# Two-layer batch-conditioned linear with LoRA first layer and selected second-layer weights

A Trainium2 kernel in raw Bass, and a series of changes to it. Each change is traced through the code, then its result is given.

The kernel sorts 32 batches on chip by weight id, in four groups of eight, so that the first two batches of every quad share one second-layer weight. The first layer uses a seven-product block scheme with LoRA terms, and the second layer multiplies its result by selected `w1` parts with an identity added. Sync loads `raw` slots in the order of `splits`, Pool forms sums and adds `eye_s`, Scalar writes high halves of operands and Vector low halves, and Tensor runs the list `blocks`. Accumulators go through `cb` into `ops` for the second layer and through `ost` to `out`. Counting semaphores order everything: `s_raw`, `s_pool`, `s_hi` and `s_lo` follow a split, `s_mm` counts finished blocks, and `s_ev0`, `s_ev1` and `s_out` release banks and staging slots.

## The inputs

The reference program's inputs, by name, type and shape:

~~~text
x: float32 [32, 128, 2048]
itok_B_1_7: int32 [32]
itok_B_1_14: int32 [32]
L0_cond_weight: float32 [2048, 2048]
L0_cond_bias: float32 [2048]
L0_cond_lora_a_weights: float32 [8, 16, 2048]
L0_cond_lora_b_weights: float32 [8, 2048, 16]
L0_cond_scaling_factors: float32 [8]
L1_cond_weight: float32 [16, 2048, 2048]
~~~

## The kernel

This version passes the check below.

~~~python
from contextlib import ExitStack
import concourse.bass as bass
from concourse import mybir
F32 = mybir.dt.float32
F32R = mybir.dt.float32r
I32 = mybir.dt.int32
ALU = mybir.AluOpType
P = 128
NB = 32
T = 16
HT = 8
G = 4
NG = 4
NQ = 8
NA = 8
RANK = 16
NW = 16
C1 = 4
NU = 8
K = 7
LORA_K = (2, 3, 5, 6)
NRAW = 8
NWS = 4
NOST = 4
LB0 = 3
IDS = 5 * NB + 3
STEP = 2048.0
WARM = 11
MM = 0.2267
LEAD = 8.0
SAVE_AFTER = 5
def plan_blocks():
    blocks = []
    held = []
    for g in range(NG):
        for k in range(K):
            if k in (2, 5):
                blocks.append(("LA", g, 1 if k == 2 else 3))
            late = []
            for o in range(HT):
                blocks.append(("W", g, k, o))
                if held:
                    blocks += held
                    held = []
                if k == 6:
                    late.append(("LB", g, k, o))
                    if o:
                        blocks.append(late.pop(0))
            if k in (0, 4):
                blocks.append(("LA", g, 0 if k == 0 else 2))
            held += late
        for h in range(2):
            for kc in range(C1):
                for u in range(NU):
                    for j in range(3):
                        blocks.append(("S", g, h, kc, u, j))
                        if held:
                            blocks += held
                            held = []
    return blocks
COST = {"W": 24 * MM, "LA": 16 * MM, "LB": 0.24}
LORA_COST = 0.24
def raws_of(kind, index):
    if kind == "W":
        g, k, o = index
        if g and k in (1, 4, 5, 6):
            return [("scratch", k, o)]
        return [[("w0", o, 0)],
                [("w0", o, 0), ("w0", o + HT, 0), ("w0", o + HT, 1)],
                [("w0", o, 1)],
                [("w0", o + HT, 1)],
                [("w0", o + HT, 0), ("w0", o, 0)],
                [("scratch", 1, o), ("w0", o, 1)],
                [("w0", o + HT, 0), ("w0", o + HT, 1)]][k]
    if kind == "XH":
        return [("x", 0, 0, index[1], 0)] if index[0] == 0 else []
    if kind == "X":
        g, k, b = index
        b11, b21, b12, b22 = (("x", g, h, b, i) for h in range(2) for i in range(2))
        return [[b11],
                [b12, b22, b11],
                [b21],
                [("t2", g, b), b21],
                [b12, b22],
                [b22],
                [b11, b12]][k]
    if kind == "LA":
        g, i = index
        if i == 3:
            return [("a0", g, 1, 0), ("a0", g, 1, 1)]
        return [("a0", g, i // 2, i % 2)]
    if kind == "BS":
        return [("bt",) + index]
    if kind == "S":
        return [("w1",) + index]
    return []
def saved(kind, index):
    return (kind == "W" and index[0] == 0 and index[1] in (1, 4, 5, 6)) or (kind == "X" and index[1] == 1)
def pool_steps(kind, index):
    if kind == "W":
        g, k, o = index
        steps = []
        if g == 0:
            steps = {1: ["sub"], 4: ["sub"], 5: ["sub"], 6: ["add"]}.get(k, [])
        if k in (0, 3) or (g == 0 and k in (4, 6)):
            steps = steps + ["eye"]
        return steps
    if kind == "X":
        return {1: ["sub", "add"], 3: ["sub"], 4: ["sub"], 6: ["sub"]}.get(index[1], [])
    if kind == "LA":
        return {2: ["neg"], 3: ["add"]}.get(index[1], [])
    if kind == "S":
        g, h, kc, u, j = index
        return ["eye2"] if u // 2 == kc else []
    return []
def program(nc, xt, a0, w0, w1, bt, bias, ids, half, scal, eye, out):
    blocks = plan_blocks()
    at = {b: n for n, b in enumerate(blocks)}
    ts, te, now = [], [], 0.0
    for b in blocks:
        ts.append(now)
        now += COST[b[0]] if b[0] != "S" else (12 if b[5] == 0 else 6) * MM
        now += LORA_COST if b[0] == "W" and b[2] in (2, 3, 5) else 0.0
        te.append(now)
    slots = [b for b in blocks if b[0] in ("W", "LA", "S")]
    slot_of = {b: n for n, b in enumerate(slots)}
    def slot_done(n):
        b = slots[n]
        return at[b[:5] + (2,)] if b[0] == "S" and b[5] == 1 else at[b]
    def half_of(g, k):
        return (g + k) % 2
    def unit_of(g, s):
        return (HT * ((g + 1) % 2) if s < HT else HT * (g % 2)) + s % HT
    def half_done(g, k):
        if k >= 2:
            return at["LA", g, (k - 2) // 2] if k in (2, 6) else at["W", g, k - 2, HT - 1]
        if g == 0:
            return None
        return at["S", g - 1, 1, C1 - 1, 3 if k == 0 else NU - 1, 2]
    def y_done(g, h, u):
        if h == 1:
            return at["S", g, 0, C1 - 1, u, 2]
        return at["W", g, 6 if u >= 4 else 5, HT - 1]
    splits = []
    for n, b in enumerate(slots):
        free = te[slot_done(n - NWS)] if n >= NWS else -100.0 + n
        splits.append((max(free + 0.2, ts[at[b]] - LEAD if n > 1 else -100), ts[at[b]], b[0], b[1:]))
    for g in range(NG):
        for k in range(K):
            n = half_done(g, k)
            need = ts[at["LA", g, 1 if k == 2 else 3] if k in (2, 5) else at["W", g, k, 0]]
            free = te[n] if n is not None else -42.0 + 42.0 * k
            for b in range(G):
                if g == k == 0:
                    splits += [(-42.0 + b, need, "XH", (0, b)), (-38.0 + b, need, "XH", (1, b))]
                    continue
                key = free + 0.3 + (need - free) * (b + 0.2) / 4.6
                splits.append((key, need, "X", (g, k, b)))
        for h in range(2):
            for u in range(NU):
                free, need = te[y_done(g, h, u)], ts[at["S", g, h, 0, u, 0]]
                if h == 1:
                    key = free + 3.0
                elif u < 4:
                    key = free + 4.0 + 9.0 * u
                else:
                    key = free + 1.5 + 3.0 * (u - 4)
                splits.append((key, need, "Y", (g, h, u)))
        for i, k in enumerate(LORA_K):
            for q in range(2):
                need = ts[at["W", g, k, 0]]
                splits.append((need - 16.0 + q, need, "BS", (g, i, q)))
    splits.sort()
    number = {(kind, *index): n for n, (_, _, kind, index) in enumerate(splits)}
    def x_split(g, k, part=1):
        if g == k == 0:
            return max(number["XH", part, b] for b in range(G))
        return max(number["X", g, k, b] for b in range(G))
    place, prior, landed, raws = [], [], [], {}
    owner = [None] * NRAW
    fills = [0] * NRAW
    saves, save_count = {}, [0] * NRAW
    pool_no, pool_total = {}, 0
    for n, (_, _, kind, index) in enumerate(splits):
        raws[n] = []
        for what in raws_of(kind, index):
            r = len(place)
            k = r % NRAW
            place.append(k)
            prior.append(owner[k])
            fills[k] += 16 * {"a0": G, "bt": 2}.get(what[0], 1)
            landed.append(fills[k])
            raws[n].append((r, what))
            owner[k] = r
        if saved(kind, index):
            save_count[raws[n][-1][0] % NRAW] += 16
            saves[n] = (raws[n][-1][0], save_count[raws[n][-1][0] % NRAW])
        for step, what in enumerate(pool_steps(kind, index)):
            pool_total += 1
            pool_no[n, step] = pool_total
    split_of = {}
    for n in raws:
        for i, (r, what) in enumerate(raws[n]):
            split_of[r] = (n, i, what)
    dadd_no = {number["W", 0, 1, o]: o + 1 for o in range(HT)}
    ev_no, count = {}, 0
    for g in range(NG):
        for k in range(1, K):
            for o in range(HT):
                for part in range(2 if k in (4, 6) else 1):
                    count += 1
                    ev_no[g, k, o, part] = count
    def out_no(g, h, kc, b):
        return ((g * 2 + h) * C1 + kc) * G + b
    with ExitStack() as ctx:
        def sb(name, shape, dt=F32):
            return ctx.enter_context(nc.sbuf_tensor(name, shape, dt))
        def sem(name):
            return ctx.enter_context(nc.semaphore(name))
        ops = sb("ops", [P, 2 * HT, 2, 512], F32R)
        cb = sb("cb", [P, 4, HT, 512])
        ws = sb("ws", [P, NWS, 2, 1024], F32R)
        raw = sb("raw", [P, NRAW, 1024])
        bs = sb("bs", [P, 2, 2, 1024], F32R)
        lows = sb("lows", [P, G * P], F32R)
        ost = sb("ost", [P, NOST, 512])
        eye_s = sb("eye_s", [P, P])
        bias_s = sb("bias_s", [P, T])
        sorted_f = sb("sorted_f", [P, NB])
        order_i = sb("order_i", [1, 5, NB], I32)
        mask = sb("mask", [P, NB])
        part_s = sb("part_s", [P, NB])
        half_s = sb("half_s", [P, NB])
        scal_s = sb("scal_s", [P, NA])
        first = cb[:, 3].rearrange("p o n -> p (o n)")
        wide = first[0:NB, 0:P]
        ids_i = first[0:NB, 128:128 + IDS].bitcast(I32)
        ids_f = first[0:NB, 384:384 + IDS]
        row_f, index_row = ids_f[:, 0:NB + 1], ids_f[:, NB + 1:2 * NB + 2]
        index_col, id14_col = ids_f[:, 2 * NB + 1:2 * NB + 2], ids_f[:, NB:NB + 1]
        id7_col = ids_f[:, 2 * NB + 2:2 * NB + 3]
        sides = ids_f[:, 2 * NB + 3:4 * NB + 3].rearrange("p (s n) -> p s n", s=2)
        places = ids_f[:, 4 * NB + 3:5 * NB + 3]
        near = first[0:NB, 640:704].rearrange("p (s n) -> p s n", s=2)
        base, pair, key = (first[0:NB, c:c + NB + 1] for c in (704, 740, 776))
        below, put, ones = (first[0:NB, c:c + NB] for c in (812, 844, 876))
        rank, odd_i = first[0:NB, 908:909], first[0:NB, 912:912 + NB + 1].bitcast(I32)
        bank = [ctx.enter_context(nc.psum_tensor(f"acc{i}", [P, 512], F32)) for i in range(8)]
        acca = bank[7]
        s_const = sem("s_const")
        s_eye = sem("s_eye")
        s_ids = sem("s_ids")
        s_ones = sem("s_ones")
        s_key = sem("s_key")
        s_count = sem("s_count")
        s_put = sem("s_put")
        s_order = sem("s_order")
        s_mask = sem("s_mask")
        s_first = [sem(f"s_first{b}") for b in range(G)]
        s_raw = [sem(f"s_raw{i}") for i in range(NRAW)]
        s_save = [sem(f"s_save{i}") for i in range(NRAW)]
        s_pool = sem("s_pool")
        s_dadd = sem("s_dadd")
        s_hi = sem("s_hi")
        s_lo = sem("s_lo")
        s_mm = sem("s_mm")
        s_ev0 = sem("s_ev0")
        s_v = sem("s_v")
        s_low = sem("s_low")
        s_ev1 = sem("s_ev1")
        s_out = [sem(f"s_out{i}") for i in range(NOST)]
        w0_sums = nc.dram_tensor("w0_sums", (4, HT, P, 1024), F32).ap()
        x_sums = nc.dram_tensor("x_sums", (NG, G, P, 1024), F32).ap()
        sum_of = {1: 0, 4: 1, 5: 2, 6: 3}
        def raw_tile(n, i):
            kind, index = splits[n][2:4]
            t = raw[:, place[raws[n][i][0]], :]
            if kind == "BS":
                return t[0:2 * RANK]
            return t[:, 0:512] if kind == "LA" else t
        def cube(g, h, u):
            return cb[:, 2 * h + u // 4, 2 * u % HT:2 * u % HT + 2, :]
        def bank_of(b):
            if b[0] in ("W", "LB"):
                _, g, k, o = b
                return bank[o % 4] if k == 6 else bank[4 + (HT * k + o) % 3]
            return None
        def l1_bank(h, kc, b):
            return bank[(0 if (h * C1 + kc) % 2 else 4) + b]
        scalar_tasks, vector_tasks, stores = [], [], []
        for n, (key_, _, kind, index) in enumerate(splits):
            scalar_tasks.append((key_, n, "hi", index))
            vector_tasks.append((key_ + 1.2, n, "lo", index))
            if n in dadd_no:
                vector_tasks.append((key_ - 0.5, n, "dadd", index))
        vector_tasks.append((20.0, 0, "mask", None))
        for g in range(NG):
            for i in range(2):
                vector_tasks.append((te[at["LA", g, 2 * i + 1]] + 0.2, 2 * g + i, "low", None))
            for o in range(HT):
                scalar_tasks.append((te[at["W", g, 0, o]] + 0.5, g * HT + o, "ev0", (g, 0, o, 0)))
                for k in range(1, K):
                    vector_tasks.append((te[at["W", g, k, o]] + 0.5, 0, "ev0", (g, k, o, 0)))
                    if k in (4, 6):
                        b = ("LB" if k == 6 else "W", g, k, o)
                        vector_tasks.append((te[at[b]] + 0.5, 1, "ev0", (g, k, o, 1)))
            for h in range(2):
                for kc in range(C1):
                    for b in range(G):
                        end = te[at["S", g, h, kc, NU - 1, max(0, b - 1)]]
                        i = out_no(g, h, kc, b)
                        scalar_tasks.append((end + 0.6, i, "ev1", (g, h, kc, b)))
                        stores.append((end + 3.0, i, (g, h, kc, b)))
        scalar_tasks.sort(key=lambda t: t[:2])
        vector_tasks.sort(key=lambda t: t[:2])
        stores.sort()
        def load_order(eng, what, q, first=0, last=G):
            top = (NB, NW, NA, 2)[what]
            lo, hi = (G * q + first, G * q + last) if what < 3 else (2 * q + 1, 2 * q + 2)
            _, values = nc.values_load_multi_w_load_instructions(
                order_i[0:1, what, lo:hi], engines=[eng.engine], min_val=0, max_val=top - 1)
            return values
        def load_flags(eng, what, top):
            _, values = nc.values_load_multi_w_load_instructions(
                order_i[0:1, what, 0:T], engines=[eng.engine], min_val=0, max_val=top)
            return values
        block = ctx.enter_context(nc.Block())
        @block.sync
        def _(eng):
            registers = {}
            def order(q, what):
                if (what, q) not in registers:
                    registers.pop((what, q - 4 if what == 0 else q - 2), None)
                    registers[what, q] = load_order(eng, what, q)
                return registers[what, q]
            eng.dma_start(ids_i, ids).then_inc(s_ids, 16)
            eng.dma_start(eye_s[:], eye).then_inc(s_eye, 16)
            def store(i, where):
                g, h, kc, b = where
                batch = order(2 * g + h, 0)[b]
                eng.wait_ge(s_ev1, i + 1)
                eng.dma_start(out[bass.ds(batch, 1), :, kc * 512:(kc + 1) * 512].rearrange("a p n -> (a p) n"),
                              ost[:, i % NOST, :]).then_inc(s_out[i % NOST], 16)
            def save(n):
                kind, index = splits[n][2:4]
                r, _ = saves[n]
                if n in dadd_no:
                    eng.wait_ge(s_dadd, dadd_no[n])
                else:
                    eng.wait_ge(s_pool, pool_no[n, len(pool_steps(kind, index)) - 1])
                dst = w0_sums[sum_of[index[1]], index[2]] if kind == "W" else x_sums[index[0], index[2]]
                eng.dma_start(dst, raw[:, place[r], :]).then_inc(s_save[place[r]], 16)
            stored, waiting, ordered, batches = 0, [], False, []
            for r in range(len(place)):
                n, i, what = split_of[r]
                while waiting and raws[waiting[0]][-1][0] + SAVE_AFTER <= r:
                    save(waiting.pop(0))
                if prior[r] is not None:
                    m, j, _ = split_of[prior[r]]
                    while stored < len(stores) and stores[stored][0] <= splits[m][0]:
                        store(*stores[stored][1:])
                        stored += 1
                    kind, index = splits[m][2:4]
                    if kind == "XH":
                        m = number["XH", 1, index[1]]
                    if j + 1 < len(raws[m]):
                        if m in dadd_no and j == 1:
                            eng.wait_ge(s_dadd, dadd_no[m])
                        else:
                            eng.wait_ge(s_pool, pool_no[m, j])
                    else:
                        eng.wait_ge(s_lo, m + 1)
                        if m in saves:
                            eng.wait_ge(s_save[place[r]], saves[m][1])
                if what[0] not in ("w0", "scratch", "t2") and not ordered:
                    ordered = True
                    eng.wait_ge(s_order, 1)
                dst, done = raw[:, place[r], :], s_raw[place[r]]
                if what[0] == "w0":
                    eng.dma_start(dst, w0[what[1], what[2]]).then_inc(done, 16)
                elif what[0] == "scratch":
                    eng.dma_start(dst, w0_sums[sum_of[what[1]], what[2]]).then_inc(done, 16)
                elif what[0] == "t2":
                    eng.dma_start(dst, x_sums[what[1], what[2]]).then_inc(done, 16)
                elif what[0] == "x" and splits[n][2] == "XH":
                    b = what[3]
                    batches.append(load_order(eng, 0, 0, b, b + 1)[0])
                    src = xt[bass.ds(batches[b], 1), 0].rearrange("a p n -> (a p) n")
                    eng.dma_start(dst[:, 0:512], src[:, 0:512]).then_inc(done, 16)
                    if b == G - 1:
                        for c in range(G):
                            src = xt[bass.ds(batches[c], 1), 0].rearrange("a p n -> (a p) n")
                            late = raw[:, place[raws[number["XH", 0, c]][0][0]], 512:1024]
                            eng.dma_start(late, src[:, 512:1024]).then_inc(s_first[c], 16)
                        registers[0, 0] = batches
                elif what[0] == "x":
                    _, g, h, b, ih = what
                    src = xt[bass.ds(order(2 * g + h, 0)[b], 1), ih].rearrange("a p n -> (a p) n")
                    eng.dma_start(dst, src).then_inc(done, 16)
                elif what[0] == "a0":
                    _, g, h, ih = what
                    for b in range(G):
                        src = a0[bass.ds(order(2 * g + h, 2)[b], 1), ih].rearrange("a p n -> (a p) n")
                        eng.dma_start(dst[:, P * b:P * b + P], src).then_inc(done, 16)
                elif what[0] == "bt":
                    _, g, k, q = what
                    h, oh = k // 2, k % 2
                    for b in range(2):
                        src = bt[bass.ds(order(2 * g + h, 2)[2 * q + b], 1), :, oh * 1024:(oh + 1) * 1024]
                        eng.dma_start(dst[RANK * b:RANK * (b + 1)], src.rearrange("a r n -> (a r) n"))\
                            .then_inc(done, 16)
                else:
                    _, g, h, kc, u, j = what
                    q = 2 * g + h
                    src = w1[bass.ds(order(q, 1)[j + (j > 0)], 1), kc, u].rearrange("a p n -> (a p) n")
                    cond = {"cond": order(q, 3)[0], "cond_hint": False} if j == 2 else {}
                    eng.dma_start(dst, src, **cond).then_inc(done, 16)
                if r == 14:
                    eng.dma_start(half_s[:], half).then_inc(s_const, 16)
                    eng.dma_start(scal_s[:], scal).then_inc(s_const, 16)
                    eng.dma_start(bias_s[:], bias).then_inc(s_const, 16)
                if n in saves and i + 1 == len(raws[n]):
                    waiting.append(n)
            for i in range(stored, len(stores)):
                store(*stores[i][1:])
            for k in range(NOST):
                eng.wait_ge(s_out[k], 16 * (NB * C1 // NOST))
        @block.gpsimd
        def _(eng):
            eng.memset(ones, 1.0).then_inc(s_ones, 1)
            eng.wait_ge(s_eye, 16)
            for n, (_, _, kind, index) in enumerate(splits):
                steps = pool_steps(kind, index)
                for i, step in enumerate(steps):
                    if step in ("sub", "add"):
                        for j in range(2):
                            if not (i and j == 0):
                                r = raws[n][i + j][0]
                                eng.wait_ge(s_raw[place[r]], landed[r])
                        if i:
                            eng.wait_ge(s_pool, pool_no[n, i - 1])
                        a, b = raw_tile(n, i), raw_tile(n, i + 1)
                        eng.tensor_tensor(b, b, a, ALU.subtract if step == "sub" else ALU.add).then_inc(s_pool, 1)
                        continue
                    r = raws[n][-1][0]
                    t = raw_tile(n, len(raws[n]) - 1)
                    if i:
                        eng.wait_ge(s_pool, pool_no[n, i - 1])
                    else:
                        eng.wait_ge(s_raw[place[r]], landed[r])
                    if step == "eye":
                        v = t[:, P * index[2]:P * index[2] + P]
                        eng.tensor_tensor(v, v, eye_s[:], ALU.add).then_inc(s_pool, 1)
                    elif step == "neg":
                        eng.tensor_scalar(t, t, -1.0, None, ALU.mult).then_inc(s_pool, 1)
                    else:
                        c = 2 * index[3] % 4
                        for s2 in range(2):
                            v = t[:, 512 * s2 + P * (c + s2):512 * s2 + P * (c + s2) + P]
                            ins = eng.tensor_tensor(v, v, eye_s[:], ALU.add)
                        ins.then_inc(s_pool, 1)
        def a_view(n):
            return ws[:, n % NWS, 0, :].rearrange("p (t n) -> p t n", t=HT)
        def split_views(n):
            kind, index = splits[n][2:4]
            if kind == "BS":
                g, i, q = index
                src, dst = raw_tile(n, 0), bs[:, i % 2, q, :]
                return [(src, dst[0:32]), (src, dst[32:64])], [(src, None, dst[96:128]), (src, dst[0:32], dst[64:96])]
            if kind == "Y":
                g, h, u = index
                k = unit_of(g, 2 * u)
                v, hi, lo = cube(g, h, u), ops[:, k:k + 2, 0, :], ops[:, k:k + 2, 1, :]
                return [(v, hi)], [(v, hi, lo)]
            if kind == "XH":
                part, b = index
                t = raw_tile(number["XH", 0, b], 0)[:, 512 * part:512 * part + 512]
                i = 4 * part
                v = t.rearrange("p (t n) -> p t n", t=4)
                hi, lo = (ops[:, i:i + 4, w, P * b:P * b + P] for w in range(2))
                return [(v, hi)], [(v, hi, lo)]
            t = raw_tile(n, len(raws[n]) - 1)
            if kind == "X":
                g, k, b = index
                i = HT * half_of(g, k)
                v = t.rearrange("p (t n) -> p t n", t=HT)
                hi, lo = (ops[:, i:i + HT, w, P * b:P * b + P] for w in range(2))
            elif kind == "LA":
                v = t.rearrange("p (b t r) -> p t b r", t=HT, r=RANK)
                dst = a_view(slot_of[(kind,) + index]).rearrange("p t (b r) -> p t b r", r=RANK)
                hi, lo = dst[:, :, 0:G], dst[:, :, G:2 * G]
            else:
                k = slot_of[(kind,) + index] % NWS
                v, hi, lo = t, ws[:, k, 0, :], ws[:, k, 1, :]
            return [(v, hi)], [(v, hi, lo)]
        @block.scalar
        def _(eng):
            for _, n, what, index in scalar_tasks:
                if what == "ev1":
                    g, h, kc, b = index
                    if n >= NOST:
                        eng.wait_ge(s_out[n % NOST], 16 * (n // NOST))
                    eng.wait_ge(s_mm, at["S", g, h, kc, NU - 1, max(0, b - 1)] + 1)
                    eng.copy(ost[:, n % NOST, :], l1_bank(h, kc, b)[:]).then_inc(s_ev1, 1)
                    continue
                if what == "ev0":
                    g, k, o, _ = index
                    if g:
                        eng.wait_ge(s_lo, number["Y", g - 1, 0, o // 2] + 1)
                    eng.wait_ge(s_mm, at["W", g, k, o] + 1)
                    eng.copy(cb[:, 0, o, :], bank_of(("W", g, k, o))[:]).then_inc(s_v, 1)
                    continue
                kind = splits[n][2]
                if n in dadd_no:
                    eng.wait_ge(s_dadd, dadd_no[n])
                elif pool_steps(kind, index):
                    eng.wait_ge(s_pool, pool_no[n, len(pool_steps(kind, index)) - 1])
                elif raws[n]:
                    r = raws[n][-1][0]
                    eng.wait_ge(s_raw[place[r]], landed[r])
                elif kind == "XH":
                    eng.wait_ge(s_first[index[1]], 16)
                if kind in ("W", "LA", "S"):
                    m = slot_of[(kind,) + index]
                    if m >= NWS:
                        eng.wait_ge(s_mm, slot_done(m - NWS) + 1)
                elif kind == "X":
                    m = half_done(*index[:2])
                    if m is not None:
                        eng.wait_ge(s_mm, m + 1)
                elif kind == "Y":
                    g, h, u = index
                    eng.wait_ge(s_mm, y_done(g, h, u) + 1)
                    final = ((g, 2, 2 * u + 1, 0), (g, 4, 2 * u - HT + 1, 1),
                             (g, 6, 2 * u + 1, 0), (g, 6, 2 * u - HT + 1, 1))[2 * h + u // 4]
                    eng.wait_ge(s_ev0, ev_no[final])
                elif kind == "BS":
                    g, i, q = index
                    if i >= 2:
                        eng.wait_ge(s_mm, at["W", g, LORA_K[i - 2], HT - 1] + 1)
                    elif g:
                        eng.wait_ge(s_mm, at["LB" if i else "W", g - 1, LORA_K[i + 2], HT - 1] + 1)
                for src, hi in split_views(n)[0]:
                    ins = eng.copy(hi, src)
                ins.then_inc(s_hi, 1)
        @block.vector
        def _(eng):
            eng.wait_ge(s_ids, 16)
            eng.tensor_copy(ids_f, ids_i).then_inc(s_key, 1)
            eng.wait_ge(s_key, 1)
            eng.scalar_tensor_tensor(out=near, in0=row_f[:, 0:NB].unsqueeze(1).to_broadcast([NB, 2, NB]),
                                     scalar=id14_col, in1=sides, op0=ALU.is_equal, op1=ALU.mult).then_inc(s_key, 1)
            eng.scalar_tensor_tensor(out=base, in0=row_f, scalar=float(NB), in1=index_row,
                                     op0=ALU.mult, op1=ALU.add).then_inc(s_key, 1)
            eng.wait_ge(s_count, 1)
            before, after = (acca[0:NB, c:c + NB + 1] for c in (0, NB + 1))
            eng.tensor_copy(odd_i, before).then_inc(s_key, 1)
            eng.wait_ge(s_key, 4)
            eng.tensor_scalar(odd_i, odd_i, 1, None, ALU.bitwise_and).then_inc(s_key, 1)
            eng.wait_ge(s_key, 5)
            eng.scalar_tensor_tensor(out=pair, in0=odd_i, scalar=STEP, in1=after,
                                     op0=ALU.mult, op1=ALU.add).then_inc(s_key, 1)
            eng.wait_ge(s_key, 6)
            eng.scalar_tensor_tensor(out=key, in0=pair, scalar=STEP, in1=base,
                                     op0=ALU.min, op1=ALU.subtract).then_inc(s_key, 1)
            eng.wait_ge(s_key, 7)
            eng.tensor_scalar(below, key[:, 0:NB], key[:, NB:NB + 1], None, ALU.is_gt).then_inc(s_key, 1)
            eng.wait_ge(s_key, 8)
            eng.tensor_reduce(rank, below, mybir.AxisListType.X, ALU.add).then_inc(s_key, 1)
            eng.wait_ge(s_key, 9)
            eng.tensor_scalar(put, places, rank[:, 0:1], None, ALU.is_equal).then_inc(s_key, 1)
            eng.tensor_copy(wide, id7_col.to_broadcast([NB, P])).then_inc(s_key, 1)
            eng.wait_ge(s_put, 1)
            eng.tensor_copy(order_i[:, 0:2, :].rearrange("p k b -> p (k b)"), acca[0:1, 128:128 + 2 * NB])\
                .then_inc(s_order, 1)
            eng.wait_ge(s_put, 2)
            eng.tensor_copy(sorted_f[:], bank[6][:, 0:NB]).then_inc(s_order, 1)
            eng.wait_ge(s_order, 2)
            eng.tensor_copy(order_i[:, 2, :], sorted_f[0:1]).then_inc(s_order, 1)
            pairs = order_i[:, 1, :].rearrange("p (q two) -> p q two", two=2)
            eng.tensor_tensor(order_i[:, 3, 0:T], pairs[:, :, 0], pairs[:, :, 1], ALU.not_equal)\
                .then_inc(s_order, 1)
            eng.wait_ge(s_order, 4)
            eng.tensor_scalar(order_i[:, 4, 0:T], order_i[:, 3, 0:T], -3.0, 3.0, ALU.mult, ALU.add)\
                .then_inc(s_order, 1)
            idsb_f = sorted_f[:]
            for _, n, what, index in vector_tasks:
                if what == "mask":
                    eng.wait_ge(s_const, 48)
                    eng.tensor_scalar(mask[:], idsb_f, 0.0, scal_s[:, 0:1], ALU.is_equal, ALU.mult)\
                        .then_inc(s_mask, 1)
                    for a in range(1, NA):
                        eng.tensor_scalar(part_s[:], idsb_f, float(a), scal_s[:, a:a + 1], ALU.is_equal,
                                          ALU.mult).then_inc(s_mask, 1)
                        eng.wait_ge(s_mask, 2 * a)
                        eng.tensor_tensor(mask[:], mask[:], part_s[:], ALU.add).then_inc(s_mask, 1)
                        eng.wait_ge(s_mask, 2 * a + 1)
                    eng.tensor_tensor(mask[:], mask[:], half_s[:], ALU.mult).then_inc(s_mask, 1)
                    eng.wait_ge(s_mask, 2 * NA)
                    continue
                if what == "dadd":
                    eng.wait_ge(s_pool, pool_no[n, 0])
                    r = raws[n][2][0]
                    eng.wait_ge(s_raw[place[r]], landed[r])
                    a, b = raw_tile(n, 1), raw_tile(n, 2)
                    eng.tensor_tensor(b, b, a, ALU.add).then_inc(s_dadd, 1)
                    continue
                if what == "low":
                    g, i = n // 2, n % 2
                    eng.wait_ge(s_mm, at["LA", g, 2 * i + 1] + 1)
                    if n:
                        eng.wait_ge(s_mm, at["W", g, 3, HT - 1] + 1 if i else at["LB", g - 1, 6, HT - 1] + 1)
                    for q in range(2):
                        b, to_ = G * n + 2 * q, 2 * P * q
                        for src_row, to in ((32 * q, 0), (32 * q, 64), (64 + 32 * q, 96)):
                            m = mask[src_row:src_row + 32, b:b + 2].unsqueeze(2).to_broadcast([32, 2, P])
                            acc = acca[src_row:src_row + 32, to_:to_ + 2 * P].rearrange("p (b t) -> p b t", b=2)
                            dst = lows[to:to + 32, to_:to_ + 2 * P].rearrange("p (b t) -> p b t", b=2)
                            ins = eng.tensor_tensor(dst, acc, m, ALU.mult)
                    ins.then_inc(s_low, 1)
                    eng.wait_ge(s_low, 2 * n + 1)
                    for b in range(G):
                        src_row, cols = 32 * (b // 2), slice(P * b, P * b + P)
                        ins = eng.scalar_tensor_tensor(
                            out=lows[32:64, cols], in0=acca[src_row:src_row + 32, cols],
                            scalar=mask[src_row:src_row + 32, G * n + b:G * n + b + 1], in1=lows[0:32, cols],
                            op0=ALU.mult, op1=ALU.subtract)
                    ins.then_inc(s_low, 1)
                    continue
                if what == "ev0":
                    g, k, o, part = index
                    acc = bank_of(("W", g, k, o))[:]
                    b = ("LB" if k == 6 and part else "W", g, k, o)
                    c11, c21, c12, c22 = (cb[:, i, o, :] for i in range(4))
                    lo_bias, hi_bias = bias_s[:, o:o + 1], bias_s[:, HT + o:HT + o + 1]
                    if k in (1, 2):
                        eng.wait_ge(s_v, g * HT + o + 1)
                    if g and (k, part) in ((1, 0), (3, 0), (4, 0)):
                        h, u = {1: (1, 0), 3: (0, 4), 4: (1, 4)}[k]
                        eng.wait_ge(s_lo, number["Y", g - 1, h, u + o // 2] + 1)
                    if k in (3, 4, 5):
                        eng.wait_ge(s_ev0, ev_no[g, 1, o, 0] if k == 3 else ev_no[g, k - 1, o, 0])
                    if k == 2:
                        eng.wait_ge(s_ev0, ev_no[g, 1, o, 0])
                    if k == 6:
                        eng.wait_ge(s_ev0, ev_no[g, 4, o, 0] if part else ev_no[g, 5, o, 0])
                    eng.wait_ge(s_mm, at[b] + 1)
                    if k == 1:
                        ins = eng.tensor_tensor(c12, acc, c11, ALU.add)
                    elif k == 2:
                        ins = eng.scalar_tensor_tensor(out=c11, in0=acc, scalar=lo_bias, in1=c11,
                                                       op0=ALU.add, op1=ALU.add)
                    elif k == 3:
                        ins = eng.scalar_tensor_tensor(out=c21, in0=acc, scalar=hi_bias, in1=c12,
                                                       op0=ALU.add, op1=ALU.add)
                    elif k == 4 and part == 0:
                        ins = eng.tensor_tensor(c22, acc, c12, ALU.add)
                    elif k == 4:
                        ins = eng.tensor_tensor(c21, acc, c21, ALU.add)
                    elif k == 5:
                        ins = eng.scalar_tensor_tensor(out=c12, in0=acc, scalar=lo_bias, in1=c12,
                                                       op0=ALU.add, op1=ALU.add)
                    elif part == 0:
                        ins = eng.tensor_tensor(c12, acc, c12, ALU.add)
                    else:
                        ins = eng.scalar_tensor_tensor(out=c22, in0=acc, scalar=hi_bias, in1=c22,
                                                       op0=ALU.add, op1=ALU.add)
                    ins.then_inc(s_ev0, 1)
                    continue
                eng.wait_ge(s_hi, n + 1)
                for src, hi, lo in split_views(n)[1]:
                    ins = eng.tensor_tensor(lo, src, hi, ALU.subtract) if hi is not None else eng.tensor_copy(lo, src)
                ins.then_inc(s_lo, 1)
        @block.tensor
        def _(eng):
            eng.wait_ge(s_ones, 1)
            eng.wait_ge(s_key, 2)
            for side in range(2):
                c = (NB + 1) * side
                eng.matmul(acca[0:NB, c:c + NB], ones, near[:, side, :], start=True, stop=True)
                ins = eng.matmul(acca[0:NB, c + NB:c + NB + 1], near[:, side, :], ones[:, 0:1], start=True, stop=True)
            ins.then_inc(s_count, 1)
            eng.wait_ge(s_key, 10)
            eng.matmul(acca[0:1, 128:128 + NB], index_col, put, start=True, stop=True)
            eng.matmul(acca[0:1, 128 + NB:128 + 2 * NB], id14_col, put, start=True, stop=True).then_inc(s_put, 1)
            eng.wait_ge(s_key, 11)
            eng.matmul(bank[6][:, 0:NB], wide, put, start=True, stop=True).then_inc(s_put, 1)
            eng.wait_ge(s_hi, 1)
            for i in range(WARM):
                eng.matmul(bank[0][:], ws[:, 0, 0, 0:P], ws[:, 0, 0, 0:512], start=True, stop=True)
            eng.wait_ge(s_order, 5)
            differ, turned = load_flags(eng, 3, 1), load_flags(eng, 4, 3)
            for blk in blocks:
                if blk[0] == "LA":
                    _, g, i = blk
                    k = (0, 2, 4, 5)[i]
                    n, h = slot_of[blk], HT * half_of(g, k)
                    eng.wait_ge(s_lo, number[blk] + 1)
                    if i % 2:
                        eng.wait_ge(s_lo, x_split(g, k) + 1)
                    elif i == 0 and g:
                        eng.wait_ge(s_ev1, out_no(g - 1, 1, 2, 3) + 1)
                    elif i == 2:
                        eng.wait_ge(s_low, 4 * g + 2)
                    for t in range(HT):
                        for w in range(2):
                            ins = eng.matmul(acca[:], a_view(n)[:, t, :], ops[:, h + t, w, :],
                                             start=(i % 2 == 0 and t == 0 and w == 0),
                                             stop=(i % 2 == 1 and t == HT - 1 and w == 1))
                    ins.then_inc(s_mm, 1)
                elif blk[0] == "W":
                    _, g, k, o = blk
                    n, h, acc = slot_of[blk] % NWS, HT * half_of(g, k), bank_of(blk)[:]
                    if o == 0 and k not in (2, 5):
                        eng.wait_ge(s_lo, x_split(g, k, 0) + 1)
                    eng.wait_ge(s_lo, number[blk] + 1)
                    if k == 6:
                        if o >= 4:
                            eng.wait_ge(s_ev0, ev_no[g, 6, o - 4, 1])
                        elif g:
                            eng.wait_ge(s_ev1, out_no(g - 1, 1, 3, o) + 1)
                    elif k == 0 and o < 3:
                        if g:
                            eng.wait_ge(s_ev1, out_no(g - 1, 1, 2, o) + 1)
                    else:
                        k2, o2 = (HT * k + o - 3) // HT, (HT * k + o - 3) % HT
                        if k2 == 0:
                            eng.wait_ge(s_v, g * HT + o2 + 1)
                        else:
                            eng.wait_ge(s_ev0, ev_no[g, k2, o2, 1 if k2 == 4 else 0])
                    for t in range(HT):
                        wh, wl = ws[:, n, 0, P * t:P * t + P], ws[:, n, 1, P * t:P * t + P]
                        xh, xl = ops[:, h + t, 0, :], ops[:, h + t, 1, :]
                        if g == k == o == 0 and t == 4:
                            eng.wait_ge(s_lo, x_split(g, k) + 1)
                        eng.matmul(acc, wh, xh, start=(t == 0), stop=False)
                        eng.matmul(acc, wh, xl, start=False, stop=False)
                        if t == HT - 1 and k in (2, 3, 5):
                            i = LORA_K.index(k)
                            if o == 0:
                                eng.wait_ge(s_lo, max(number["BS", g, i, q] for q in range(2)) + 1)
                                eng.wait_ge(s_low, 4 * g + 2 * (i // 2) + 2)
                            for q in range(2):
                                cols = slice(2 * P * q, 2 * P * q + 2 * P)
                                eng.matmul(acc[:, cols], bs[:, i % 2, q, P * o:P * o + P], lows[:, cols],
                                           start=False, stop=False)
                        ins = eng.matmul(acc, wl, xh, start=False, stop=(t == HT - 1))
                    ins.then_inc(s_mm, 1)
                elif blk[0] == "LB":
                    _, g, k, o = blk
                    acc = bank_of(blk)[:]
                    if o == 0:
                        eng.wait_ge(s_lo, max(number["BS", g, 3, q] for q in range(2)) + 1)
                    eng.wait_ge(s_ev0, ev_no[g, 6, o, 0])
                    for q in range(2):
                        cols = slice(2 * P * q, 2 * P * q + 2 * P)
                        ins = eng.matmul(acc[:, cols], bs[:, 1, q, P * o:P * o + P], lows[:, cols],
                                         start=False, stop=True, skip_group_check=True)
                    ins.then_inc(s_mm, 1)
                else:
                    _, g, h, kc, u, j = blk
                    c = h * C1 + kc
                    if u == 0:
                        for b in ((0, 1), (2,), (3,))[j]:
                            if c >= 2:
                                eng.wait_ge(s_ev1, out_no(g, (c - 2) // C1, (c - 2) % C1, b) + 1)
                            elif c == 1:
                                eng.wait_ge(s_ev0, ev_no[g, 6, 4 + b, 1])
                            elif b < 3:
                                eng.wait_ge(s_ev0, ev_no[g, 5, 5 + b, 0])
                            else:
                                eng.wait_ge(s_low, 4 * g + 4)
                    if kc == 0 and j == 0:
                        eng.wait_ge(s_lo, number["Y", g, h, u] + 1)
                    eng.wait_ge(s_lo, number[blk] + 1)
                    n = slot_of[blk] % NWS
                    for s2 in range(2):
                        unit = unit_of(g, 2 * u) + s2
                        wh, wl = (ws[:, n, w, 512 * s2:512 * s2 + 512] for w in range(2))
                        if j == 2:
                            m = (n - 1) % NWS
                            q = 2 * (2 * g + h) + 1
                            slot = differ[q] + m if m < n else turned[q]
                            wh, wl = (ws[:, bass.ds(slot, 1), w, 512 * s2:512 * s2 + 512]
                                      .rearrange("p a n -> p (a n)") for w in range(2))
                        for b in ((0, 1), (2,), (3,))[j]:
                            acc = l1_bank(h, kc, b)[:]
                            yh, yl = (ops[:, unit, w, P * b:P * b + P] for w in range(2))
                            begin, end = u == 0 and s2 == 0, u == NU - 1 and s2 == 1
                            eng.matmul(acc, yh, wh, start=begin, stop=False)
                            eng.matmul(acc, yh, wl, start=False, stop=False)
                            ins = eng.matmul(acc, yl, wh, start=False, stop=end)
                    ins.then_inc(s_mm, 1)
def kernel(x, itok_B_1_7, itok_B_1_14, L0_cond_weight, L0_cond_bias, L0_cond_lora_a_weights,
           L0_cond_lora_b_weights, L0_cond_scaling_factors, L1_cond_weight):
    import numpy as np
    import concourse.bacc as bacc
    from concourse.bass_utils import run_bass_kernel_spmd as run
    c = np.ascontiguousarray
    x = np.asarray(x)
    at = np.arange(NB)
    quad, lane, id14 = at // G, at % G, np.asarray(itok_B_1_14)
    places = np.where(lane < 2, 2 * quad + lane, NB // 2 + 2 * quad + lane - 2)
    arrays = {
        "xt": c(x.reshape(NB, P, 2, HT, P).transpose(0, 2, 4, 3, 1)).reshape(NB, 2, P, HT * P),
        "a0": c(np.asarray(L0_cond_lora_a_weights).reshape(NA, RANK, 2, HT, P).transpose(0, 2, 4, 3, 1))
        .reshape(NA, 2, P, HT * RANK),
        "w0": c(np.asarray(L0_cond_weight).reshape(T, P, 2, HT, P).transpose(0, 2, 4, 3, 1)).reshape(T, 2, P, HT * P),
        "w1": c(np.asarray(L1_cond_weight).reshape(NW, C1, 512, NU, 2, P).transpose(0, 1, 3, 5, 4, 2))
        .reshape(NW, C1, NU, P, 1024),
        "bt": c(np.asarray(L0_cond_lora_b_weights).transpose(0, 2, 1)),
        "bias": c(np.asarray(L0_cond_bias).reshape(T, P).T),
        "ids": c(np.hstack([np.tile(id14, (NB, 1)), id14[:, None], np.tile(at, (NB, 1)), at[:, None],
                            np.asarray(itok_B_1_7)[:, None], at[:, None] < at, STEP * (at[:, None] > at),
                            np.tile(places, (NB, 1))]).astype(np.int32)),
        "half": c((np.arange(P)[:, None] % 32 // RANK == np.arange(NB)[None, :] % 2).astype(np.float32)),
        "scal": c(np.broadcast_to(np.asarray(L0_cond_scaling_factors).reshape(1, NA), (P, NA))),
        "eye": np.eye(P, dtype=np.float32),
    }
    nc = bacc.Bacc("TRN2", target_bir_lowering=False, num_devices=1, dynamic_dma_scratch_size=1024)
    aps = {name: nc.dram_tensor(name, a.shape, mybir.dt.from_np(a.dtype), kind="ExternalInput").ap()
           for name, a in arrays.items()}
    o = nc.dram_tensor("out", (NB, P, T * P), F32, kind="ExternalOutput").ap()
    program(nc, **aps, out=o)
    r = run(nc, [arrays], core_ids=[0])
    return r.results[0]["out"]
~~~

## The check

Each version is built for the chip and then run in the instruction-level simulator with its race detector on. The run must end, and the outputs must be finite and agree with the reference within bounds. A version can fail by a data race (a PSUM bank conflict among them), a semaphore race, a deadlock, NaN or inf, wrong values, a read of memory that it has not written, or a refusal by the build. The simulator fills memory that was never written with NaN and refuses most reads of bytes that still belong to an earlier tile.

## Change 1, to the kernel above

~~~diff
--- before.py
+++ after.py
@@ -574,7 +574,7 @@
             eng.tensor_copy(order_i[:, 0:2, :].rearrange("p k b -> p (k b)"), acca[0:1, 128:128 + 2 * NB])\
                 .then_inc(s_order, 1)
             eng.wait_ge(s_put, 2)
-            eng.tensor_copy(sorted_f[:], bank[6][:, 0:NB]).then_inc(s_order, 1)
+            eng.tensor_copy(sorted_f[:], acca[:, 192:192 + NB]).then_inc(s_order, 1)
             eng.wait_ge(s_order, 2)
             eng.tensor_copy(order_i[:, 2, :], sorted_f[0:1]).then_inc(s_order, 1)
             pairs = order_i[:, 1, :].rearrange("p (q two) -> p q two", two=2)
@@ -684,7 +684,7 @@
             eng.matmul(acca[0:1, 128:128 + NB], index_col, put, start=True, stop=True)
             eng.matmul(acca[0:1, 128 + NB:128 + 2 * NB], id14_col, put, start=True, stop=True).then_inc(s_put, 1)
             eng.wait_ge(s_key, 11)
-            eng.matmul(bank[6][:, 0:NB], wide, put, start=True, stop=True).then_inc(s_put, 1)
+            eng.matmul(acca[:, 192:192 + NB], wide, put, start=True, stop=True).then_inc(s_put, 1)
             eng.wait_ge(s_hi, 1)
             for i in range(WARM):
                 eng.matmul(bank[0][:], ws[:, 0, 0, 0:P], ws[:, 0, 0, 0:512], start=True, stop=True)
~~~

The matmul of `wide` with `put` now writes columns 192 to 223 of `acca` instead of `bank[6]`, and the copy into `sorted_f` reads them there. Two things are to be checked: whether that `start=True` matmul leaves `acca[0:1, 128:128 + 2 * NB]` intact for the Vector copy that may run beside it, and whether the first `LA` matmul into `acca` is ordered after the `sorted_f` copy.

Vector's `order_i` copy reads `acca[0:1, 128:128 + 2 * NB]`, and its only wait on Tensor is `eng.wait_ge(s_put, 1)`, raised by the `id14_col` matmul. The `wide` matmul waits for `eng.wait_ge(s_key, 11)`. The eleventh `s_key` increment is the copy into `wide`, which Vector issues before the `order_i` copy. From then on Tensor may write columns 192 to 223 while Vector reads columns 128 to 191. `start=True` clears written-bits and no data, and the columns are disjoint.

The bank is shared all the same. `acca` is `bank[7]`, one 2 KiB bank, and the read at partition 0 lies in the first quadrant of a write over 128 partitions. The Trainium skill, page "PSUM — Partial Sum Buffer", counts two engines on one bank and quadrant at once as a collision, disjoint bytes included.

The first `LA` matmul is ordered: Tensor passes `eng.wait_ge(s_order, 5)` before any block, and the `sorted_f` copy is the second of those five increments. The unordered write and `order_i` read in bank 7 remain, and they are a data race.

Verdict: it fails with a data race.

Result: the version failed with a data race.

~~~text
PsumBankConflict: PSUM bank conflict (core 0): DVE READ(acc7) and the earlier PE WRITE(acc7) both use PSUM bank 7, partitions 0-31, and nothing orders them: the earlier instruction is PE instruction #7 and engine DVE is only synchronized with PE instructions through #6. Two engines may not access one 2048-byte PSUM bank within the same 32-partition quadrant at the same time, reads included and whether or not their bytes overlap (here partitions 0-127 on PE and 0-0 on DVE): the bank is one single-ported RAM per partition and the hardware does not arbitrate. On trn2 the NEFF runs to completion and NRT reports TRAINIUM_NC_ERROR_TYPE_PSUM_COLLISION (NRT_EXEC_COMPLETED_WITH_ERR, code 1004), a colliding read can return corrupted data and a colliding Activation or DVE write is mostly dropped; measured for every pairing of a PE write, an Activation read or write and a DVE read or write in one block, clean across quadrants and across banks. Order the two with a semaphore wait, or put them on different banks. (neuron-cc's scheduler fences such pairs, in a pass concourse does not run; Tile serializes the accesses to each PSUM bank.)
[cut]
~~~

## Change 2, to the kernel above

~~~diff
--- before.py
+++ after.py
@@ -16,6 +16,7 @@
 RANK = 16
 NW = 16
 C1 = 4
+PART = (1, 0, 3, 2)
 NU = 8
 K = 7
 LORA_K = (2, 3, 5, 6)
@@ -111,7 +112,7 @@
         return {2: ["neg"], 3: ["add"]}.get(index[1], [])
     if kind == "S":
         g, h, kc, u, j = index
-        return ["eye2"] if u // 2 == kc else []
+        return ["eye2"] if u // 2 == PART[kc] else []
     return []
 def program(nc, xt, a0, w0, w1, bt, bias, ids, half, scal, eye, out):
     blocks = plan_blocks()
@@ -339,7 +340,7 @@
                 g, h, kc, b = where
                 batch = order(2 * g + h, 0)[b]
                 eng.wait_ge(s_ev1, i + 1)
-                eng.dma_start(out[bass.ds(batch, 1), :, kc * 512:(kc + 1) * 512].rearrange("a p n -> (a p) n"),
+                eng.dma_start(out[bass.ds(batch, 1), :, PART[kc] * 512:PART[kc] * 512 + 512].rearrange("a p n -> (a p) n"),
                               ost[:, i % NOST, :]).then_inc(s_out[i % NOST], 16)
             def save(n):
                 kind, index = splits[n][2:4]
@@ -412,7 +413,7 @@
                 else:
                     _, g, h, kc, u, j = what
                     q = 2 * g + h
-                    src = w1[bass.ds(order(q, 1)[j + (j > 0)], 1), kc, u].rearrange("a p n -> (a p) n")
+                    src = w1[bass.ds(order(q, 1)[j + (j > 0)], 1), PART[kc], u].rearrange("a p n -> (a p) n")
                     cond = {"cond": order(q, 3)[0], "cond_hint": False} if j == 2 else {}
                     eng.dma_start(dst, src, **cond).then_inc(done, 16)
                 if r == 14:
@@ -431,6 +432,8 @@
             eng.wait_ge(s_eye, 16)
             for n, (_, _, kind, index) in enumerate(splits):
                 steps = pool_steps(kind, index)
+                if kind == "X" and index[0] and index[1] == 1 and index[2] == 0:
+                    eng.wait_ge(s_mm, at["S", index[0] - 1, 1, C1 - 1, NU - 1, 2] + 1)
                 for i, step in enumerate(steps):
                     if step in ("sub", "add"):
                         for j in range(2):
@@ -466,7 +469,7 @@
             if kind == "BS":
                 g, i, q = index
                 src, dst = raw_tile(n, 0), bs[:, i % 2, q, :]
-                return [(src, dst[0:32]), (src, dst[32:64])], [(src, None, dst[96:128]), (src, dst[0:32], dst[64:96])]
+                return [(src, dst[r:r + 32]) for r in (32, 96, 0)], [(src, dst[0:32], dst[64:96])]
             if kind == "Y":
                 g, h, u = index
                 k = unit_of(g, 2 * u)
@@ -669,7 +672,7 @@
                     continue
                 eng.wait_ge(s_hi, n + 1)
                 for src, hi, lo in split_views(n)[1]:
-                    ins = eng.tensor_tensor(lo, src, hi, ALU.subtract) if hi is not None else eng.tensor_copy(lo, src)
+                    ins = eng.tensor_tensor(lo, src, hi, ALU.subtract)
                 ins.then_inc(s_lo, 1)
         @block.tensor
         def _(eng):
~~~

Output parts are processed in the order `PART`, Pool waits on `s_mm` before the first `X` split of `k == 1` in later groups, and Scalar now writes `bs` rows 96 to 127. Two things are to be checked: whether `w1` load, `eye2` and `out` store all name the same part, and whether the `s_mm` count Pool awaits is reachable without any later Pool step.

The `w1` load reads part `PART[kc]`, `pool_steps` tests `u // 2 == PART[kc]`, and the store starts at column `PART[kc] * 512`. Input feature `256 * u + 128 * s2 + p` meets its own output column in part `u // 2`. For `kc` = 0 all three name part 1: `u` 2 and 3 get `eye_s`, and columns 512 to 1023 are stored. `PART` permutes 0 to 3, so each part is written once.

Pool waits for the count that `half_done(g, 1)` already makes Scalar await at the same split. A slot split's key is at most its block's `ts` + 0.2, while `X` (g, 1, 0) lies above `te` + 0.3 of that last `S`. Every Pool step and load for blocks up to it therefore stands earlier in `splits`, and the count is reachable.

In `bs`, three Scalar copies and one Vector subtraction fill all 128 rows. Scalar's queue is strict FIFO, and its third copy raises `s_hi`. Its `s_mm` wait for `BS` stands before all three copies. No triple has `hi` equal to `None`, so the plain `ALU.subtract` serves all.

Verdict: it passes the check.

Result: the version passed the check.

## Change 3, on top of change 2

~~~diff
--- before.py
+++ after.py
@@ -432,8 +432,6 @@
             eng.wait_ge(s_eye, 16)
             for n, (_, _, kind, index) in enumerate(splits):
                 steps = pool_steps(kind, index)
-                if kind == "X" and index[0] and index[1] == 1 and index[2] == 0:
-                    eng.wait_ge(s_mm, at["S", index[0] - 1, 1, C1 - 1, NU - 1, 2] + 1)
                 for i, step in enumerate(steps):
                     if step in ("sub", "add"):
                         for j in range(2):
~~~

Pool no longer waits on `s_mm` for the previous group's last `S` block before the first `X` split of `k == 1`. Two things are to be checked: whether `s_raw` and `s_pool` alone order Pool's `tensor_tensor` on those `raw` tiles, and whether Scalar's own `half_done` wait keeps `ops` from being overwritten before the previous group's matmuls have read it.

Pool's steps for `X` (g, 1, b) touch three `raw` tiles and never `ops`. Step 0 waits on `s_raw` for raws 0 and 1 at their `landed` counts and writes tile 1. Step 1 waits on `s_raw` for raw 2 and on `s_pool` at `pool_no[n, 0]`, then writes tile 2. Sync refills a slot only after `s_pool`, `s_dadd` or `s_lo` shows the old owner consumed, and after `s_save` where it was saved. Every access to these tiles is ordered without `s_mm`.

`X` (g, 1, b) goes into half `(g + 1) % 2` of `ops`. For group g - 1, `unit_of` puts `u` 4 to 7 in that half, and their last reader is block `("S", g - 1, 1, 3, 7, 2)`. `half_done(g, 1)` returns exactly this block, and Scalar waits `eng.wait_ge(s_mm, m + 1)` before each such copy. The block's last matmul raises `s_mm`, and matmuls complete in program order. Vector writes the low half only after `s_hi` at `n + 1`. Neither write can pass a matmul that still reads the half.

Verdict: it passes the check.

Result: the version passed the check.

## Change 4, to the kernel above

~~~diff
--- before.py
+++ after.py
@@ -16,6 +16,7 @@
 RANK = 16
 NW = 16
 C1 = 4
+PART = (1, 0, 3, 2)
 NU = 8
 K = 7
 LORA_K = (2, 3, 5, 6)
@@ -111,7 +112,7 @@
         return {2: ["neg"], 3: ["add"]}.get(index[1], [])
     if kind == "S":
         g, h, kc, u, j = index
-        return ["eye2"] if u // 2 == kc else []
+        return ["eye2"] if u // 2 == PART[kc] else []
     return []
 def program(nc, xt, a0, w0, w1, bt, bias, ids, half, scal, eye, out):
     blocks = plan_blocks()
~~~

A tuple `PART` is added, and `pool_steps` chooses the `S` tiles that receive `eye2` by `PART[kc]` instead of `kc`. Two things are to be checked: whether the tiles now chosen hold the diagonal of the `w1` part that Sync loads for that `kc`, and whether `pool_no` and the Scalar waits on `s_pool` follow the same new choice.

Sync still loads `w1[..., kc, u]`, and `store` still writes columns `kc * 512` onward. In a loaded tile, column n of half `s2` belongs to output feature 512 * kc + n, and partition p to input feature 256 * u + 128 * s2 + p. They coincide only where `u // 2` equals `kc`. For `kc` = 0 the test `u // 2 == PART[0]` picks `u` 2 and 3, inputs 512 to 1023. There `eye2` adds 1 where column n meets input 512 + n. The true diagonal in `u` 0 and 1 receives nothing, so the chosen tiles do not hold it.

`pool_no` is numbered by looping over `pool_steps(kind, index)`, Pool's loop calls the same function, and Scalar tests it before waiting on `s_pool`. Tiles that lose the step fall to Scalar's `s_raw` wait at `landed`. All three follow the new choice, so nothing hangs or races.

Every output column thus gains the second-layer input of a feature 512 away in place of its own. The numbers are finite and wrong in all four parts.

Verdict: it gives wrong values.

Result: the version gave wrong values.

~~~text
output 0 (32, 128, 2048): relative error 1.049e+00 (under 2e-2 is asked for); farthest at (15, 92, 1500): 51.22463607788086 for -2.247765064239502
~~~
